# A change to a kernel

A Trainium2 kernel in Tile for eight cores. Each change is traced through the code before it is run; then its result is given, and at the end why.

## The inputs

From the reference program:

~~~python
kernel_name = 'mk_seq_preln_d1_jaxref_r2_4bee9c'
~~~

The reference program's inputs, by name, type and shape, before any split over the cores:

~~~text
L0_attn_x: bfloat16 [8, 1024, 512]
L0_attn_in_proj_w: bfloat16 [2048, 512]
L0_attn_conv_w: bfloat16 [1024, 1, 4]
L0_attn_conv_b: bfloat16 [1024]
L0_attn_x_proj_w: bfloat16 [33, 1024]
L0_attn_dt_w: bfloat16 [1024, 1]
L0_attn_dt_b: bfloat16 [1024]
L0_attn_A_log: bfloat16 [16]
L0_attn_D_param: bfloat16 [1024]
L0_attn_out_proj_w: bfloat16 [512, 1024]
L0_ffn_rhs: bfloat16 [512, 512]
~~~

## The kernel

This version passes the check below. Lines that stand in the diff are not repeated here, as marked.

~~~python
from contextlib import ExitStack
from concourse import bass, mybir
from concourse.kernels.custom_comms.mesh import tile_mesh_allgather_device
from concourse.masks import make_identity
# ... lines 5 to 10 stand in the diff
L = 1024
D = 512
DI = 1024
# ... lines 14 to 20 stand in the diff
    nc = tc.nc
    out = outs[0]
    es = ExitStack()
    const = es.enter_context(tc.tile_pool(name="const", bufs=1))
    big = es.enter_context(tc.tile_pool(name="big", bufs=1))
    psum = es.enter_context(tc.tile_pool(name="psum", bufs=4, space=bass.MemoryType.PSUM))
# ... lines 27 to 84 stand in the diff
        if flip[0]:
# ... lines 86 to 284 stand in the diff
            qT = po.tile([128, D], BF16, name="qT")
            nc.scalar.copy(out=qT[:], in_=pt[:, 0:D])
            pa2 = ps()
# ... lines 288 to 298 stand in the diff
~~~

## The check

Each version is built for the chip and then run in the instruction-level simulator with its race detector on. The run must end, and the outputs must be finite and agree with the reference within bounds. A version can fail by a data race, a semaphore race, a deadlock, NaN or inf, wrong values, a read of memory that it has not written, or a refusal by the build. The simulator fills memory that was never written with NaN and refuses most reads of bytes that still belong to an earlier tile. Tile gives a tile its slot at its first write; tiles of one tag take their slots in the order in which the code first writes them, while other ready work may be reordered; a deadlock over slots is found when the kernel is built.

## Change 1, to the kernel above

~~~diff
--- before.py
+++ after.py
@@ -5,6 +5,7 @@
 F32 = mybir.dt.float32
 BF16 = mybir.dt.bfloat16
 FP16 = mybir.dt.float16
+I32 = mybir.dt.int32
 ACT = mybir.ActivationFunctionType
 OP = mybir.AluOpType
 AX = mybir.AxisListType
@@ -14,7 +15,10 @@
 S = 16
 NCH = 8
 CLN = 23.02585092994046
+DEAD = 87.5
 MAGIC = 12582912.0
+RW = 2 * DI + 66
+TS = (16, 32, 64, 128)
 def input_shard_spec():
     return {"L0_attn_x": (("core_a", "core_b", "hbm"), None, None)}
 def kernel(tc, ins, outs):
@@ -27,58 +31,65 @@
     def ps(dtype=F32):
         n = 1024 if dtype == F32 else 2048
         return psum.tile([128, n], dtype, tag="ps", name="ps")
+    x_sb = big.tile([128, NCH, D], BF16, name="x_sb")
+    xv = ins["L0_attn_x"].rearrange("o (c p) d -> p (o c) d", p=128)
+    xcT = big.tile([128, 8, L], BF16, name="xcT")
+    szT = big.tile([128, 8, L], BF16, name="szT")
+    du = big.tile([128, NCH, RW], BF16, name="du")
+    woT = big.tile([128, 8, D], BF16, name="woT")
+    rq = big.tile([128, 4, D], BF16, name="rq")
+    rsb = big.tile([128, D], F32, name="rsb")
+    yT = big.tile([128, 8, L], BF16, name="yT")
+    wraw = du[:].rearrange("p c w -> p (c w)")[:, 0:16 * D].rearrange("p (b d) -> p b d", d=D)
+    xn = szT[:, 0:4, :].rearrange("p a (b d) -> p (a b) d", d=D)
+    win_v = ins["L0_attn_in_proj_w"].rearrange("(b p) c -> p b c", p=128)
+    for q4 in range(4):
+        nc.sync.dma_start(out=x_sb[:, 2 * q4:2 * q4 + 2], in_=xv[:, 2 * q4:2 * q4 + 2])
+    for q4 in range(4):
+        nc.scalar.dma_start(out=wraw[:, 4 * q4:4 * q4 + 4], in_=win_v[:, 4 * q4:4 * q4 + 4])
     ident = const.tile([128, 128], BF16, name="ident")
     make_identity(nc, ident[:])
-    tri_inc = const.tile([128, 128], BF16, name="tri_inc")
-    tri_str = const.tile([128, 128], FP16, name="tri_str")
-    tri_inc16 = const.tile([128, 128], FP16, name="tri_inc16")
-    nc.gpsimd.memset(tri_inc[:], 1.0)
-    nc.gpsimd.affine_select(out=tri_inc[:], in_=tri_inc[:], pattern=[[1, 128]], compare_op=OP.is_ge,
-                            fill=0.0, base=0, channel_multiplier=-1)
-    nc.vector.tensor_copy(out=tri_inc16[:], in_=tri_inc[:])
-    nc.gpsimd.memset(tri_str[:], 1.0)
-    nc.gpsimd.affine_select(out=tri_str[:], in_=tri_str[:], pattern=[[1, 128]], compare_op=OP.is_ge,
-                            fill=0.0, base=-1, channel_multiplier=-1)
+    cb = const.tile([128, 2, 8], BF16, name="cb")
+    convw = const.tile([128, 8, 4], BF16, name="convw")
+    nc.gpsimd.dma_start(out=convw[:], in_=ins["L0_attn_conv_w"].rearrange("(b p) o k -> p b (o k)", p=128))
+    nc.gpsimd.dma_start(out=cb[:, 0, :], in_=ins["L0_attn_conv_b"].rearrange("(b p) -> p b", p=128))
+    nc.gpsimd.dma_start(out=cb[:, 1, :], in_=ins["L0_attn_D_param"].rearrange("(b p) -> p b", p=128))
+    xpraw = const.tile([33, DI], BF16, name="xpraw")
+    nc.sync.dma_start(out=xpraw[:], in_=ins["L0_attn_x_proj_w"][:, :])
+    a_raw = const.tile([128, S], BF16, name="a_raw")
+    nc.sync.dma_start(out=a_raw[:], in_=ins["L0_attn_A_log"][None, :].broadcast_to([128, S]))
+    dtw = const.tile([128, DI], BF16, name="dtw")
+    nc.sync.dma_start(out=dtw[:], in_=ins["L0_attn_dt_w"].rearrange("d o -> o d").broadcast_to([128, DI]))
+    dtb = const.tile([128, DI], BF16, name="dtb")
+    nc.sync.dma_start(out=dtb[:], in_=ins["L0_attn_dt_b"][None, :].broadcast_to([128, DI]))
+    convw_f = const.tile([128, 8, 4], F32, name="convw_f")
+    nc.vector.tensor_copy(out=convw_f[:], in_=convw[:])
+    cbf = const.tile([128, 2, 8], F32, name="cbf")
+    nc.vector.tensor_copy(out=cbf[:], in_=cb[:])
+    cln = const.tile([128, 1], F32, name="cln")
+    nc.vector.memset(cln[:], CLN)
+    tri_inc = const.tile([128, 4, 128], BF16, name="tri_inc")
+    tri_str = const.tile([128, 4, 128], FP16, name="tri_str")
+    tri_i16 = const.tile([128, 128], FP16, name="tri_i16")
+    for tile_, base in ((tri_inc, 0), (tri_str, -1)):
+        nc.gpsimd.memset(tile_[:], 1.0)
+        nc.gpsimd.affine_select(out=tile_[:], in_=tile_[:], pattern=[[0, 4], [1, 128]], compare_op=OP.is_ge,
+                                fill=0.0, base=base, channel_multiplier=-1)
+        for i, T in enumerate(TS[:3]):
+            nc.gpsimd.affine_select(out=tile_[:, i, :], in_=tile_[:, i, :], pattern=[[-T, 128 // T], [0, T]],
+                                    compare_op=OP.is_ge, fill=0.0, base=0, channel_multiplier=1)
+    nc.vector.tensor_copy(out=tri_i16[:], in_=tri_inc[:, 3, :])
     sel127 = const.tile([128, 128], BF16, name="sel127")
     nc.gpsimd.memset(sel127[:], 1.0)
     nc.gpsimd.affine_select(out=sel127[:], in_=sel127[:], pattern=[[0, 128]], compare_op=OP.is_ge,
                             fill=0.0, base=-127, channel_multiplier=1)
-    a_raw = const.tile([128, S], BF16, name="a_raw")
-    nc.sync.dma_start(out=a_raw[:], in_=ins["L0_attn_A_log"][None, :].broadcast_to([128, S]))
-    a_sc = const.tile([128, S], F32, name="a_sc")
-    nc.scalar.activation(a_sc[:], a_raw[:], ACT.Exp)
-    dtw = const.tile([128, DI], BF16, name="dtw")
-    nc.sync.dma_start(out=dtw[:], in_=ins["L0_attn_dt_w"].rearrange("d o -> o d").broadcast_to([128, DI]))
-    dtb = const.tile([128, DI], BF16, name="dtb")
-    nc.sync.dma_start(out=dtb[:], in_=ins["L0_attn_dt_b"][None, :].broadcast_to([128, DI]))
-    convw = const.tile([128, 8, 4], BF16, name="convw")
-    nc.sync.dma_start(out=convw[:], in_=ins["L0_attn_conv_w"].rearrange("(b p) o k -> p b (o k)", p=128))
-    convw_f = const.tile([128, 8, 4], F32, name="convw_f")
-    nc.vector.tensor_copy(out=convw_f[:], in_=convw[:])
-    cb = const.tile([128, 2, 8], BF16, name="cb")
-    nc.sync.dma_start(out=cb[:, 0, :], in_=ins["L0_attn_conv_b"].rearrange("(b p) -> p b", p=128))
-    nc.sync.dma_start(out=cb[:, 1, :], in_=ins["L0_attn_D_param"].rearrange("(b p) -> p b", p=128))
-    cbf = const.tile([128, 2, 8], F32, name="cbf")
-    nc.vector.tensor_copy(out=cbf[:], in_=cb[:])
-    xcT = big.tile([128, 8, L], BF16, name="xcT")
-    szT = big.tile([128, 8, L], BF16, name="szT")
-    x_sb = big.tile([128, NCH, D], BF16, name="x_sb")
-    nc.sync.dma_start(out=x_sb[:], in_=ins["L0_attn_x"].rearrange("o (c p) d -> p (o c) d", p=128))
-    woT = big.tile([128, 8, D], BF16, name="woT")
-    rq = big.tile([128, 4, D], BF16, name="rq")
-    rsb = big.tile([128, D], F32, name="rsb")
-    xp = big.tile([128, NCH, 33], F32, name="xp")
-    delta = big.tile([128, NCH, DI], BF16, name="delta")
-    u = big.tile([128, NCH, DI], BF16, name="u")
-    def transpose_blocks(dst_fn, src_fn, n, k_of):
-        i = 0
-        while i < n:
-            cnt = min(16, n - i)
-            p = ps(BF16)
-            for j in range(cnt):
-                nc.tensor.transpose(p[:, j * 128:(j + 1) * 128], src_fn(i + j), ident[:])
-            dst_fn(i, cnt, p)
-            i += cnt
+    ind = const.tile([128, NCH, 32], FP16, name="ind")
+    nc.gpsimd.memset(ind[:], 0.0)
+    for tl, T in enumerate(TS):
+        for c in range(NCH):
+            nc.vector.memset(ind[0:T, c, tl * 8 + c:tl * 8 + c + 1], 1.0)
+    id32 = const.tile([32, 32], F32, name="id32")
+    nc.vector.tensor_copy(out=id32[:], in_=ident[0:32, 0:32])
     flip = [0]
     def evac(dst, src):
         flip[0] ^= 1
@@ -86,199 +97,309 @@
             nc.vector.tensor_copy(out=dst, in_=src)
         else:
             nc.scalar.copy(out=dst, in_=src)
-    def layernorm_stats(pool, src, n, name):
-        st = pool.tile([128, n, 6], F32, name=name + "st", tag=name + "st")
-        mv = pool.tile([128, n, 2], F32, name=name + "mv", tag=name + "mv")
-        for c in range(n):
-            nc.vector.bn_stats(out=st[:, c, :], in_=src(c))
+    wk = es.enter_context(tc.tile_pool(name="wk", bufs=2))
+    pes = ExitStack()
+    pa = pes.enter_context(tc.tile_pool(name="pa", bufs=1))
+    xnT = pa.tile([128, 4, L], BF16, name="xnT")
+    winT = pa.tile([128, 4, 2 * DI], BF16, name="winT")
+    xpT = pa.tile([128, 8, 33], BF16, name="xpT")
+    diag = pa.tile([128, 8, 4, 128], BF16, name="diag")
+    xi = pa.tile([128, 8, L + 3], BF16, name="xi")
+    st = pa.tile([128, NCH, 6], F32, name="st")
+    mv = pa.tile([128, NCH, 2], F32, name="mv")
+    rs = pa.tile([128, NCH], F32, name="rs")
+    nc.vector.memset(xi[:, :, 0:3], 0.0)
+    def win_transposes(b):
+        p = ps(BF16)
+        for k in range(4):
+            for j in range(4):
+                nc.tensor.transpose(p[:, (k * 4 + j) * 128:(k * 4 + j + 1) * 128], wraw[:, b + j, k * 128:(k + 1) * 128], ident[:])
+        evac(winT[:, :, b * 128:(b + 4) * 128], p[:].rearrange("p (k t) -> p k t", k=4))
+    for g in range(2):
+        cs = slice(4 * g, 4 * g + 4)
+        for c in range(4 * g, 4 * g + 4):
+            nc.vector.bn_stats(out=st[:, c, :], in_=x_sb[:, c, :])
             nc.vector.bn_aggr(out=mv[:, c, :], in_=st[:, c, :])
-        rs = pool.tile([128, n], F32, name=name + "rs", tag=name + "rs")
-        nc.vector.tensor_scalar(out=rs[:], in0=mv[:, :, 1], scalar1=1e-5, scalar2=None, op0=OP.add)
-        nc.scalar.activation(rs[:], rs[:], ACT.Sqrt)
-        nc.vector.reciprocal(out=rs[:], in_=rs[:])
-        return mv, rs
-    with tc.tile_pool(name="pa", bufs=1) as pa:
-        mv, rs = layernorm_stats(pa, lambda c: x_sb[:, c, :], NCH, "ln1")
-        xn = pa.tile([128, NCH, D], BF16, name="xn")
-        for c in range(NCH):
+        nc.vector.tensor_scalar(out=rs[:, cs], in0=mv[:, cs, 1], scalar1=1e-5, scalar2=None, op0=OP.add)
+        nc.scalar.activation(rs[:, cs], rs[:, cs], ACT.Sqrt)
+        nc.vector.reciprocal(out=rs[:, cs], in_=rs[:, cs])
+        for c in range(4 * g, 4 * g + 4):
             nc.vector.tensor_scalar(out=xn[:, c, :], in0=x_sb[:, c, :], scalar1=mv[:, c, 0:1], scalar2=rs[:, c:c + 1],
                                     op0=OP.subtract, op1=OP.mult)
-        xnT = pa.tile([128, 4, L], BF16, name="xnT")
-        for cp in range(0, NCH, 4):
-            p = ps(BF16)
-            for c in range(4):
-                for k in range(4):
-                    nc.tensor.transpose(p[:, (k * 4 + c) * 128:(k * 4 + c + 1) * 128], xn[:, cp + c, k * 128:(k + 1) * 128], ident[:])
-            evac(xnT[:, :, cp * 128:(cp + 4) * 128], p[:].rearrange("p (k t) -> p k t", k=4))
-        winT = pa.tile([128, 4, 2 * DI], BF16, name="winT")
-        wraw = pa.tile([128, 16, D], BF16, name="wraw")
-        nc.sync.dma_start(out=wraw[:, 0:8], in_=ins["L0_attn_in_proj_w"][0:DI, :].rearrange("(b p) c -> p b c", p=128))
-        nc.scalar.dma_start(out=wraw[:, 8:16], in_=ins["L0_attn_in_proj_w"][DI:2 * DI, :].rearrange("(b p) c -> p b c", p=128))
-        for b in range(0, 16, 4):
-            p = ps(BF16)
-            for k in range(4):
-                for j in range(4):
-                    nc.tensor.transpose(p[:, (k * 4 + j) * 128:(k * 4 + j + 1) * 128], wraw[:, b + j, k * 128:(k + 1) * 128], ident[:])
-            evac(winT[:, :, b * 128:(b + 4) * 128], p[:].rearrange("p (k t) -> p k t", k=4))
-        xpraw = pa.tile([33, DI], BF16, name="xpraw")
-        nc.sync.dma_start(out=xpraw[:], in_=ins["L0_attn_x_proj_w"][:, :])
-        xpT = pa.tile([128, 8, 33], BF16, name="xpT")
         p = ps(BF16)
-        for k in range(8):
-            nc.tensor.transpose(p[:, k * 34:k * 34 + 33], xpraw[:, k * 128:(k + 1) * 128], ident[0:33, 0:33])
-        nc.vector.tensor_copy(out=xpT[:], in_=p[:, 0:8 * 34].rearrange("p (k t) -> p k t", t=34)[:, :, 0:33])
-        woraw = pa.tile([128, 4, DI], BF16, name="woraw")
-        nc.scalar.dma_start(out=woraw[:], in_=ins["L0_attn_out_proj_w"].rearrange("(b p) d -> p b d", p=128))
-        for k0 in range(0, 8, 4):
-            p = ps(BF16)
-            for k in range(4):
-                for b in range(4):
-                    nc.tensor.transpose(p[:, (k * 4 + b) * 128:(k * 4 + b + 1) * 128], woraw[:, b, (k0 + k) * 128:(k0 + k + 1) * 128], ident[:])
-            evac(woT[:, k0:k0 + 4, :], p[:].rearrange("p (k t) -> p k t", k=4))
-        rraw = pa.tile([128, 4, D], BF16, name="rraw")
-        nc.scalar.dma_start(out=rraw[:], in_=ins["L0_ffn_rhs"].rearrange("(b p) d -> p b d", p=128))
-        rT = pa.tile([128, 4, D], BF16, name="rT")
-        p = ps(BF16)
-        for n in range(4):
-            for b in range(4):
-                nc.tensor.transpose(p[:, (n * 4 + b) * 128:(n * 4 + b + 1) * 128], rraw[:, b, n * 128:(n + 1) * 128], ident[:])
-        evac(rT[:], p[:].rearrange("p (k t) -> p k t", k=4))
-        rsc = pa.tile([128, 4], F32, name="rsc")
-        nc.vector.tensor_reduce(out=rsc[:], in_=rT[:], axis=AX.X, op=OP.max, apply_absolute_value=True)
-        nc.vector.tensor_scalar(out=rsc[:], in0=rsc[:], scalar1=1e-12, scalar2=1.0 / 127.0, op0=OP.max, op1=OP.mult)
-        rin = pa.tile([128, 4], F32, name="rin")
-        nc.vector.reciprocal(out=rin[:], in_=rsc[:])
-        rqf = pa.tile([128, 4, D], F32, name="rqf")
-        rqT = pa.tile([128, 4, D], BF16, name="rqT")
-        for n in range(4):
-            nc.vector.tensor_scalar(out=rqf[:, n, :], in0=rT[:, n, :], scalar1=rin[:, n:n + 1], scalar2=MAGIC, op0=OP.mult, op1=OP.add)
-            nc.vector.tensor_scalar(out=rqT[:, n, :], in0=rqf[:, n, :], scalar1=-MAGIC, scalar2=None, op0=OP.add)
-        p = ps(BF16)
-        for k in range(4):
-            for n in range(4):
-                nc.tensor.transpose(p[:, (k * 4 + n) * 128:(k * 4 + n + 1) * 128], rqT[:, n, k * 128:(k + 1) * 128], ident[:])
-        evac(rq[:], p[:].rearrange("p (k t) -> p k t", k=4))
-        scr = nc.dram_tensor("rscale_scr", [4, 128], F32)
-        nc.sync.dma_start(out=scr[:, :].rearrange("n p -> p n"), in_=rsc[:])
-        nc.sync.dma_start(out=rsb[:], in_=scr[:, :].rearrange("n p -> (n p)")[None, :].broadcast_to([128, D]))
-        diag = pa.tile([128, 32, 128], BF16, name="diag")
-        for i in range(32):
-            nc.gpsimd.tensor_scalar(out=diag[:, i, :], in0=ident[:], scalar1=convw_f[:, i // 4, i % 4:i % 4 + 1], scalar2=0.0,
-                                    op0=OP.mult, op1=OP.add)
-        xi = pa.tile([128, 8, L + 3], BF16, name="xi")
-        nc.vector.memset(xi[:, :, 0:3], 0.0)
-        for b in range(8):
-            p = ps()
-            for h in range(2):
-                for k in range(4):
-                    nc.tensor.matmul(p[:, h * 512:(h + 1) * 512], winT[:, k, b * 128:(b + 1) * 128], xnT[:, k, h * 512:(h + 1) * 512],
-                                     start=(k == 0), stop=(k == 3))
+        for c in range(4):
+            for k in range(4):
+                nc.tensor.transpose(p[:, (k * 4 + c) * 128:(k * 4 + c + 1) * 128], xn[:, 4 * g + c, k * 128:(k + 1) * 128], ident[:])
+        evac(xnT[:, :, g * 512:(g + 1) * 512], p[:].rearrange("p (k t) -> p k t", k=4))
+        win_transposes(4 * g)
+    p = ps(BF16)
+    for k in range(8):
+        nc.tensor.transpose(p[:, k * 34:k * 34 + 33], xpraw[:, k * 128:(k + 1) * 128], ident[0:33, 0:33])
+    nc.vector.tensor_copy(out=xpT[:], in_=p[:, 0:8 * 34].rearrange("p (k t) -> p k t", t=34)[:, :, 0:33])
+    DVE_CONV = (1, 3, 6)
+    for b in range(8):
+        if b not in DVE_CONV:
+            for t in range(4):
+                nc.gpsimd.tensor_scalar(out=diag[:, b, t, :], in0=ident[:], scalar1=convw_f[:, b, t:t + 1], scalar2=0.0,
+                                        op0=OP.mult, op1=OP.add)
+    dD = const.tile([128, 8, 128], BF16, name="dD")
+    for b in range(8):
+        nc.gpsimd.tensor_scalar(out=dD[:, b, :], in0=ident[:], scalar1=cbf[:, 1, b:b + 1], scalar2=0.0, op0=OP.mult, op1=OP.add)
+    def xi_mm(b):
+        p = ps()
+        for h in range(2):
+            for k in range(4):
+                nc.tensor.matmul(p[:, h * 512:(h + 1) * 512], winT[:, k, b * 128:(b + 1) * 128], xnT[:, k, h * 512:(h + 1) * 512],
+                                 start=(k == 0), stop=(k == 3))
+        if b in DVE_CONV:
+            nc.scalar.copy(out=xi[:, b, 3:], in_=p[:])
+        else:
             evac(xi[:, b, 3:], p[:])
+    def conv(b):
+        if b in DVE_CONV:
+            acc = wk.tile([128, DI], F32, name="zd", tag="zd", bufs=1)
+            nc.vector.tensor_scalar(out=acc[:], in0=xi[:, b, 0:L], scalar1=convw_f[:, b, 0:1], scalar2=None, op0=OP.mult)
+            for t in range(1, 4):
+                nc.vector.scalar_tensor_tensor(out=acc[:], in0=xi[:, b, t:t + L], scalar=convw_f[:, b, t:t + 1], in1=acc[:],
+                                               op0=OP.mult, op1=OP.add)
+            src = acc[:]
+        else:
             p2 = ps()
             for h in range(2):
                 for t in range(4):
-                    nc.tensor.matmul(p2[:, h * 512:(h + 1) * 512], diag[:, b * 4 + t, :], xi[:, b, h * 512 + t:h * 512 + t + 512],
+                    nc.tensor.matmul(p2[:, h * 512:(h + 1) * 512], diag[:, b, t, :], xi[:, b, h * 512 + t:h * 512 + t + 512],
                                      start=(t == 0), stop=(t == 3))
-            nc.scalar.activation(xcT[:, b, :], p2[:], ACT.Silu, bias=cbf[:, 0, b:b + 1])
-        for b in range(8):
-            p = ps()
-            for h in range(2):
-                for k in range(4):
-                    nc.tensor.matmul(p[:, h * 512:(h + 1) * 512], winT[:, k, DI + b * 128:DI + (b + 1) * 128], xnT[:, k, h * 512:(h + 1) * 512],
-                                     start=(k == 0), stop=(k == 3))
-            nc.scalar.activation(szT[:, b, :], p[:], ACT.Silu)
+            src = p2[:]
+        nc.scalar.activation(xcT[:, b, :], src, ACT.Silu, bias=cbf[:, 0, b:b + 1])
+    for b in range(8):
+        xi_mm(b)
+        if b:
+            conv(b - 1)
+        if b == 3:
+            win_transposes(8)
+        if b == 6:
+            win_transposes(12)
+    conv(7)
+    a_sc = const.tile([128, S], F32, name="a_sc")
+    amin = const.tile([128, 1], F32, name="amin")
+    bc = [du[:, c, 2 * DI:RW].bitcast(F32) for c in range(NCH)]
+    for c in range(NCH):
         p = ps()
-        for c in range(NCH):
-            for k in range(8):
-                nc.tensor.matmul(p[:, c * 64:c * 64 + 33], xcT[:, k, c * 128:(c + 1) * 128], xpT[:, k, :], start=(k == 0), stop=(k == 7))
-        nc.vector.tensor_copy(out=xp[:], in_=p[:, 0:512].rearrange("p (c t) -> p c t", t=64)[:, :, 0:33])
-        for c in range(NCH):
-            zd = pa.tile([128, DI], F32, name="zd", bufs=2)
-            nc.vector.scalar_tensor_tensor(out=zd[:], in0=dtw[:], scalar=xp[:, c, 0:1], in1=dtb[:], op0=OP.mult, op1=OP.add)
-            nc.scalar.activation(delta[:, c, :], zd[:], ACT.Softplus)
-            p = ps(BF16)
-            for k in range(8):
-                nc.tensor.transpose(p[:, k * 128:(k + 1) * 128], xcT[:, k, c * 128:(c + 1) * 128], ident[:])
-            nc.vector.tensor_tensor(out=u[:, c, :], in0=p[:, 0:1024], in1=delta[:, c, :], op=OP.mult)
-    ypool = es.enter_context(tc.tile_pool(name="ypool", bufs=1))
-    yT = ypool.tile([128, 8, L], F32, name="yT")
-    for b in range(8):
-        nc.gpsimd.tensor_scalar(out=yT[:, b, :], in0=xcT[:, b, :], scalar1=cbf[:, 1, b:b + 1], scalar2=0.0, op0=OP.mult, op1=OP.add)
-    wes = ExitStack()
-    wk = wes.enter_context(tc.tile_pool(name="wk", bufs=2))
-    def state_pass(s):
+        for k in range(8):
+            nc.tensor.matmul(p[:, 0:33], xcT[:, k, c * 128:(c + 1) * 128], xpT[:, k, :], start=(k == 0), stop=(k == 7))
+        nc.vector.tensor_copy(out=bc[c], in_=p[:, 0:33])
+        zd = wk.tile([128, DI], F32, name="zd", tag="zd", bufs=1)
+        nc.vector.scalar_tensor_tensor(out=zd[:], in0=dtw[:], scalar=bc[c][:, 0:1], in1=dtb[:], op0=OP.mult, op1=OP.add)
+        nc.scalar.activation(du[:, c, 0:DI], zd[:], ACT.Softplus)
+    nc.scalar.activation(a_sc[:], a_raw[:], ACT.Exp)
+    nc.vector.tensor_reduce(out=amin[:], in_=a_sc[:, 1:S], axis=AX.X, op=OP.min)
+    for c in range(NCH):
+        p = ps(BF16)
+        for k in range(8):
+            nc.tensor.transpose(p[:, k * 128:(k + 1) * 128], xcT[:, k, c * 128:(c + 1) * 128], ident[:])
+        nc.vector.tensor_tensor(out=du[:, c, DI:2 * DI], in0=p[:, 0:1024], in1=du[:, c, 0:DI], op=OP.mult)
+    fl = ps()
+    for c in range(NCH):
+        mm = wk.tile([128, DI], FP16, name="m", tag="m")
+        nc.vector.tensor_scalar(out=mm[:], in0=du[:, c, 0:DI], scalar1=amin[:, 0:1], scalar2=CLN, op0=OP.mult, op1=OP.min)
+        for h in range(2):
+            nc.tensor.matmul(fl[0:32, h * 512:(h + 1) * 512], ind[:, c, :], mm[:, h * 512:(h + 1) * 512], start=(c == 0), stop=(c == 7))
+    fmin = const.tile([32, 1], F32, name="fmin")
+    nc.vector.tensor_reduce(out=fmin[:], in_=fl[0:32, :], axis=AX.X, op=OP.min)
+    ft = ps()
+    nc.tensor.matmul(ft[0:1, 0:32], fmin[:], id32[:], start=True, stop=True)
+    fv = const.tile([1, 8], F32, name="fv")
+    nc.vector.tensor_reduce(out=fv[:, 0:1], in_=ft[0:1, 0:8], axis=AX.X, op=OP.min)
+    nc.vector.tensor_reduce(out=fv[:, 1:3], in_=ft[0:1, 8:16].rearrange("p (a b) -> p a b", b=4), axis=AX.X, op=OP.min)
+    nc.vector.tensor_reduce(out=fv[:, 3:7], in_=ft[0:1, 16:24].rearrange("p (a b) -> p a b", b=2), axis=AX.X, op=OP.min)
+    nc.vector.tensor_reduce(out=fv[:, 7:8], in_=ft[0:1, 24:32], axis=AX.X, op=OP.min)
+    fi = const.tile([1, 8], I32, name="fi")
+    nc.vector.tensor_scalar(out=fi[:], in0=fv[:], scalar1=DEAD, scalar2=None, op0=OP.is_ge)
+    def decay(dl, uu, s, tr, use_act):
+        m = wk.tile([128, DI], FP16, name="m", tag="m")
+        nc.vector.tensor_scalar(out=m[:], in0=dl, scalar1=a_sc[:, s:s + 1], scalar2=CLN, op0=OP.mult, op1=OP.min)
+        q = ps()
+        for h in range(2):
+            nc.tensor.matmul(q[:, h * 512:(h + 1) * 512], tri_str[:, tr, :], m[:, h * 512:(h + 1) * 512], start=True, stop=True)
+        P = wk.tile([128, DI], BF16, name="P", tag="P")
+        nc.scalar.activation(P[:], q[:], ACT.Exp, scale=-1.0)
+        R = wk.tile([128, DI], BF16, name="R", tag="R")
+        qc = wk.tile([128, DI], FP16, name="qc", tag="qc")
+        if use_act:
+            nc.scalar.activation(qc[:], q[:], ACT.Relu, scale=-1.0, bias=cln[:, 0:1])
+            nc.scalar.activation(R[:], qc[:], ACT.Exp, scale=-1.0, bias=cln[:, 0:1])
+        else:
+            nc.vector.tensor_scalar(out=qc[:], in0=q[:], scalar1=CLN, scalar2=None, op0=OP.min)
+            nc.scalar.activation(R[:], qc[:], ACT.Exp)
+        V = wk.tile([128, DI], BF16, name="V", tag="V")
+        nc.gpsimd.tensor_tensor(out=V[:], in0=R[:], in1=uu, op=OP.mult)
+        return m, P, V
+    def mix(P, V, b_col, tr):
+        tb = wk.tile([128, 128], BF16, name="tb", tag="tb")
+        nc.gpsimd.tensor_scalar(out=tb[:], in0=tri_inc[:, tr, :], scalar1=b_col, scalar2=0.0, op0=OP.mult, op1=OP.add)
+        w = ps()
+        for h in range(2):
+            nc.tensor.matmul(w[:, h * 512:(h + 1) * 512], tb[:], V[:, h * 512:(h + 1) * 512], start=True, stop=True)
+        X = wk.tile([128, DI], BF16, name="X", tag="X")
+        nc.vector.tensor_tensor(out=X[:], in0=w[:], in1=P[:], op=OP.mult)
+        return X
+    def cdiag(c_col):
+        dc = wk.tile([128, 128], BF16, name="dc", tag="dc")
+        nc.scalar.activation(dc[:], ident[:], ACT.Copy, scale=c_col)
+        return dc
+    def state_pass(s, first):
         hprev = None
         for c in range(NCH):
-            m = wk.tile([128, DI], FP16, name="m")
-            nc.vector.tensor_scalar(out=m[:], in0=delta[:, c, :], scalar1=a_sc[:, s:s + 1], scalar2=CLN, op0=OP.mult, op1=OP.min)
-            tb = wk.tile([128, 128], BF16, name="tb")
-            nc.gpsimd.tensor_scalar(out=tb[:], in0=tri_inc[:], scalar1=xp[:, c, 1 + s:2 + s], scalar2=0.0, op0=OP.mult, op1=OP.add)
-            dc = wk.tile([128, 128], BF16, name="dc")
-            nc.gpsimd.tensor_scalar(out=dc[:], in0=ident[:], scalar1=xp[:, c, 17 + s:18 + s], scalar2=0.0, op0=OP.mult, op1=OP.add)
-            q = ps()
-            for h in range(2):
-                nc.tensor.matmul(q[:, h * 512:(h + 1) * 512], tri_str[:], m[:, h * 512:(h + 1) * 512], start=True, stop=True)
-            P = wk.tile([128, DI], BF16, name="P")
-            nc.scalar.activation(P[:], q[:], ACT.Exp, scale=-1.0)
-            R = wk.tile([128, DI], BF16, name="R")
-            qc = wk.tile([128, DI], FP16, name="qc")
-            nc.vector.tensor_scalar(out=qc[:], in0=q[:], scalar1=CLN, scalar2=None, op0=OP.min)
-            nc.scalar.activation(R[:], qc[:], ACT.Exp)
-            V = wk.tile([128, DI], BF16, name="V")
-            nc.vector.tensor_tensor(out=V[:], in0=R[:], in1=u[:, c, :], op=OP.mult)
-            w = ps()
-            for h in range(2):
-                nc.tensor.matmul(w[:, h * 512:(h + 1) * 512], tb[:], V[:, h * 512:(h + 1) * 512], start=True, stop=True)
-            X = wk.tile([128, DI], BF16, name="X")
-            nc.vector.tensor_tensor(out=X[:], in0=w[:], in1=P[:], op=OP.mult)
-            if hprev is not None:
+            m, P, V = decay(du[:, c, 0:DI], du[:, c, DI:2 * DI], s, 3, False)
+            X = mix(P, V, bc[c][:, 1 + s:2 + s], 3)
+            dc = cdiag(bc[c][:, 17 + s:18 + s])
+            if c:
                 qi = ps()
                 for h in range(2):
-                    nc.tensor.matmul(qi[:, h * 512:(h + 1) * 512], tri_inc16[:], m[:, h * 512:(h + 1) * 512], start=True, stop=True)
-                Ai = wk.tile([128, DI], BF16, name="Ai")
+                    nc.tensor.matmul(qi[:, h * 512:(h + 1) * 512], tri_i16[:], m[:, h * 512:(h + 1) * 512], start=True, stop=True)
+                Ai = wk.tile([128, DI], BF16, name="Ai", tag="Ai")
                 nc.scalar.activation(Ai[:], qi[:], ACT.Exp, scale=-1.0)
                 hb = ps()
                 for h in range(2):
                     nc.tensor.matmul(hb[:, h * 512:(h + 1) * 512], sel127[:], hprev[:, h * 512:(h + 1) * 512], start=True, stop=True)
-                F = wk.tile([128, DI], BF16, name="F")
-                nc.vector.tensor_tensor(out=F[:], in0=hb[:], in1=Ai[:], op=OP.mult)
-                H = wk.tile([128, DI], BF16, name="H")
-                nc.vector.tensor_tensor(out=H[:], in0=X[:], in1=F[:], op=OP.add)
+                nc.vector.tensor_tensor(out=Ai[:], in0=hb[:], in1=Ai[:], op=OP.mult)
+                H = wk.tile([128, DI], BF16, name="H", tag="H")
+                nc.vector.tensor_tensor(out=H[:], in0=X[:], in1=Ai[:], op=OP.add)
             else:
                 H = X
             hprev = H
             y = ps()
             for b in range(8):
-                nc.tensor.matmul(y[:, b * 128:(b + 1) * 128], H[:, b * 128:(b + 1) * 128], dc[:], start=True, stop=True)
-            nc.vector.tensor_tensor(out=yT[:, :, c * 128:(c + 1) * 128], in0=y[:].rearrange("p (b t) -> p b t", b=8),
-                                    in1=yT[:, :, c * 128:(c + 1) * 128], op=OP.add)
-    for s in range(S):
-        state_pass(s)
-    wes.close()
-    with tc.tile_pool(name="post", bufs=2) as po:
-        gT = po.tile([128, 8, L], BF16, name="gT", bufs=1)
-        for b in range(8):
-            nc.vector.tensor_tensor(out=gT[:, b, :], in0=yT[:, b, :], in1=szT[:, b, :], op=OP.mult)
-        res = po.tile([128, NCH, D], BF16, name="res", bufs=1)
-        for c in range(NCH):
+                nc.tensor.matmul(y[:, b * 128:(b + 1) * 128], H[:, b * 128:(b + 1) * 128], dc[:], start=True, stop=not first)
+                if first:
+                    nc.tensor.matmul(y[:, b * 128:(b + 1) * 128], dD[:, b, :], xcT[:, b, c * 128:(c + 1) * 128], start=False, stop=True)
+            yv = yT[:, :, c * 128:(c + 1) * 128]
+            if first:
+                nc.scalar.copy(out=yv, in_=y[:].rearrange("p (b t) -> p b t", b=8))
+            else:
+                nc.vector.tensor_tensor(out=yv, in0=y[:].rearrange("p (b t) -> p b t", b=8), in1=yv, op=OP.add)
+    state_pass(0, True)
+    for b in range(8):
+        p = ps()
+        for h in range(2):
+            for k in range(4):
+                nc.tensor.matmul(p[:, h * 512:(h + 1) * 512], winT[:, k, DI + b * 128:DI + (b + 1) * 128], xnT[:, k, h * 512:(h + 1) * 512],
+                                 start=(k == 0), stop=(k == 3))
+        th = wk.tile([128, L], BF16, name="th", tag="th")
+        nc.scalar.activation(th[:], p[:], ACT.Tanh, scale=0.5)
+        nc.vector.scalar_tensor_tensor(out=szT[:, b, :], in0=th[:], scalar=1.0, in1=p[:], op0=OP.add, op1=OP.mult)
+    pes.close()
+    with tc.tile_pool(name="lb", bufs=1, reuse_waits="tile") as lb:
+        woraw = lb.tile([128, 4, DI], BF16, name="woraw")
+        nc.sync.dma_start(out=woraw[:], in_=ins["L0_attn_out_proj_w"].rearrange("(b p) d -> p b d", p=128))
+        rraw = lb.tile([128, 4, D], BF16, name="rraw")
+        nc.sync.dma_start(out=rraw[:], in_=ins["L0_ffn_rhs"].rearrange("(b p) d -> p b d", p=128))
+        for k0 in range(0, 8, 4):
+            p = ps(BF16)
+            for k in range(4):
+                for b in range(4):
+                    nc.tensor.transpose(p[:, (k * 4 + b) * 128:(k * 4 + b + 1) * 128], woraw[:, b, (k0 + k) * 128:(k0 + k + 1) * 128], ident[:])
+            nc.scalar.mul(out=woT[:, k0:k0 + 4, :], in_=p[:].rearrange("p (k t) -> p k t", k=4), mul=0.5)
+        rT = lb.tile([128, 4, D], BF16, name="rT")
+        p = ps(BF16)
+        for n in range(4):
+            for b in range(4):
+                nc.tensor.transpose(p[:, (n * 4 + b) * 128:(n * 4 + b + 1) * 128], rraw[:, b, n * 128:(n + 1) * 128], ident[:])
+        nc.scalar.copy(out=rT[:], in_=p[:].rearrange("p (k t) -> p k t", k=4))
+        rsc = lb.tile([128, 4], F32, name="rsc")
+        nc.vector.tensor_reduce(out=rsc[:], in_=rT[:], axis=AX.X, op=OP.max, apply_absolute_value=True)
+        nc.vector.tensor_scalar(out=rsc[:], in0=rsc[:], scalar1=1e-12, scalar2=1.0 / 127.0, op0=OP.max, op1=OP.mult)
+        rin = lb.tile([128, 4], F32, name="rin")
+        nc.vector.reciprocal(out=rin[:], in_=rsc[:])
+        rqf = lb.tile([128, 4, D], F32, name="rqf")
+        for n in range(4):
+            nc.gpsimd.tensor_scalar(out=rqf[:, n, :], in0=rT[:, n, :], scalar1=rin[:, n:n + 1], scalar2=MAGIC, op0=OP.mult, op1=OP.add)
+        rqT = lb.tile([128, 4, D], BF16, name="rqT")
+        nc.gpsimd.tensor_scalar(out=rqT[:], in0=rqf[:], scalar1=-MAGIC, scalar2=1.0, op0=OP.add, op1=OP.mult)
+        p = ps(BF16)
+        for k in range(4):
+            for n in range(4):
+                nc.tensor.transpose(p[:, (k * 4 + n) * 128:(k * 4 + n + 1) * 128], rqT[:, n, k * 128:(k + 1) * 128], ident[:])
+        nc.scalar.copy(out=rq[:], in_=p[:].rearrange("p (k t) -> p k t", k=4))
+        scr = nc.dram_tensor("rscale_scr", [4, 128], F32)
+        nc.sync.dma_start(out=scr[:, :].rearrange("n p -> p n"), in_=rsc[:])
+        nc.sync.dma_start(out=rsb[:], in_=scr[:, :].rearrange("n p -> (n p)")[None, :].broadcast_to([128, D]))
+    res_ = ExitStack()
+    rows = res_.enter_context(tc.tile_pool(name="rows", bufs=1))
+    def gather(T, c0):
+        n = 128 // T
+        t = rows.tile([128, RW], BF16, name=f"row{T}_{c0}", tag=f"row{T}_{c0 if T < 64 else (c0 // 2) % 2}")
+        for i in range(n):
+            nc.sync.dma_start(out=t[i * T:(i + 1) * T, :].bitcast(F32), in_=du[0:T, c0 + i, :].bitcast(F32))
+        return t
+    def unit(T, c0, row=None):
+        tr = TS.index(T)
+        n = 128 // T
+        r = du[:, c0, :] if T == 128 else row[:]
+        dl, uu, b_c = r[:, 0:DI], r[:, DI:2 * DI], r[:, 2 * DI:RW].bitcast(F32)
+        y = ps()
+        for s in range(1, S):
+            _, P, V = decay(dl, uu, s, tr, s % 4 == 0)
+            X = mix(P, V, b_c[:, 1 + s:2 + s], tr)
+            dc = cdiag(b_c[:, 17 + s:18 + s])
+            for b in range(8):
+                nc.tensor.matmul(y[:, b * 128:(b + 1) * 128], X[:, b * 128:(b + 1) * 128], dc[:], start=(s == 1 and b % 4 == 0), stop=(s == S - 1),
+                                 skip_group_check=True)
+        for i in range(n):
+            yv = yT[:, :, (c0 + i) * 128:(c0 + i) * 128 + T]
+            nc.vector.tensor_tensor(out=yv, in0=y[:].rearrange("p (b t) -> p b t", b=8)[:, :, i * T:(i + 1) * T], in1=yv, op=OP.add)
+    row16 = gather(16, 0)
+    row32 = [gather(32, 0), gather(32, 4)]
+    vals = [nc.values_load(fi[0:1, i:i + 1], min_val=0, max_val=1, skip_runtime_bounds_check_because="comparison result") for i in range(8)]
+    def half(h):
+        with tc.If(vals[1 + h] == 1) as cb_:
+            unit(32, 4 * h, row32[h])
+        with cb_.Else():
+            for p_ in range(2):
+                c0 = 4 * h + 2 * p_
+                with tc.If(vals[3 + 2 * h + p_] == 1) as cc_:
+                    unit(64, c0, gather(64, c0))
+                with cc_.Else():
+                    unit(128, c0)
+                    unit(128, c0 + 1)
+    with tc.If(vals[7] == 1) as cf:
+        with tc.If(vals[0] == 1) as ca:
+            unit(16, 0, row16)
+        with ca.Else():
+            half(0)
+            half(1)
+    with cf.Else():
+        for s in range(1, S):
+            state_pass(s, False)
+    res_.close()
+    po = es.enter_context(tc.tile_pool(name="post", bufs=2))
+    for hh in range(2):
+        for c in range(4 * hh, 4 * hh + 4):
+            cs = slice(c * 128, (c + 1) * 128)
+            nc.vector.tensor_tensor(out=szT[:, :, cs], in0=yT[:, :, cs], in1=szT[:, :, cs], op=OP.mult)
             p = ps()
             for k in range(8):
-                nc.tensor.matmul(p[:, 0:D], gT[:, k, c * 128:(c + 1) * 128], woT[:, k, :], start=(k == 0), stop=(k == 7))
+                nc.tensor.matmul(p[:, 0:D], szT[:, k, cs], woT[:, k, :], start=(k == 0), stop=False)
+            nc.tensor.matmul(p[:, 0:D], ident[:], x_sb[:, c, :], start=False, stop=True)
             x1 = po.tile([128, D], F32, name="x1")
-            nc.vector.tensor_tensor(out=x1[:], in0=p[:, 0:D], in1=x_sb[:, c, :], op=OP.add)
-            mv2, rs2 = layernorm_stats(po, lambda _: x1[:], 1, "ln2")
-            xn2 = po.tile([128, D], F32, name="xn2")
-            nc.vector.tensor_scalar(out=xn2[:], in0=x1[:], scalar1=mv2[:, 0, 0:1], scalar2=rs2[:, 0:1], op0=OP.subtract, op1=OP.mult)
-            am = po.tile([128, 1], F32, name="am")
-            nc.vector.tensor_reduce(out=am[:], in_=xn2[:], axis=AX.X, op=OP.max, apply_absolute_value=True)
-            ls = po.tile([128, 1], F32, name="ls")
-            nc.vector.tensor_scalar(out=ls[:], in0=am[:], scalar1=1e-12, scalar2=1.0 / 127.0, op0=OP.max, op1=OP.mult)
-            li = po.tile([128, 1], F32, name="li")
-            nc.vector.reciprocal(out=li[:], in_=ls[:])
+            sm = po.tile([128, 8], F32, name="sm")
+            nc.scalar.activation(x1[:], p[:, 0:D], ACT.Copy, accum_out=sm[:, 0:1])
+            nc.vector.tensor_scalar(out=sm[:, 1:2], in0=sm[:, 0:1], scalar1=-1.0 / D, scalar2=None, op0=OP.mult)
+            xm = po.tile([128, D], F32, name="xm")
+            nc.vector.tensor_scalar(out=xm[:], in0=x1[:], scalar1=sm[:, 1:2], scalar2=None, op0=OP.add)
+            sq = po.tile([128, D], F32, name="sq")
+            nc.scalar.activation(sq[:], xm[:], ACT.Square, accum_out=sm[:, 2:3])
+            nc.vector.tensor_reduce(out=sm[:, 4:5], in_=xm[:], axis=AX.X, op=OP.max, apply_absolute_value=True)
+            nc.vector.tensor_scalar(out=sm[:, 3:4], in0=sm[:, 2:3], scalar1=1.0 / D, scalar2=1e-5, op0=OP.mult, op1=OP.add)
+            nc.scalar.activation(sm[:, 3:4], sm[:, 3:4], ACT.Sqrt)
+            nc.vector.reciprocal(out=sm[:, 3:4], in_=sm[:, 3:4])
+            nc.vector.tensor_scalar(out=sm[:, 5:6], in0=sm[:, 4:5], scalar1=sm[:, 3:4], scalar2=1e-12, op0=OP.mult, op1=OP.max)
+            nc.vector.tensor_scalar(out=sm[:, 5:6], in0=sm[:, 5:6], scalar1=1.0 / 127.0, scalar2=None, op0=OP.mult)
+            nc.vector.reciprocal(out=sm[:, 6:7], in_=sm[:, 5:6])
             qf = po.tile([128, D], F32, name="qf")
-            nc.vector.tensor_scalar(out=qf[:], in0=xn2[:], scalar1=li[:, 0:1], scalar2=MAGIC, op0=OP.mult, op1=OP.add)
+            nc.vector.tensor_scalar(out=qf[:], in0=xm[:], scalar1=sm[:, 3:4], scalar2=sm[:, 6:7], op0=OP.mult, op1=OP.mult)
             qb = po.tile([128, D], BF16, name="qb")
-            nc.vector.tensor_scalar(out=qb[:], in0=qf[:], scalar1=-MAGIC, scalar2=None, op0=OP.add)
+            nc.vector.tensor_scalar(out=qb[:], in0=qf[:], scalar1=MAGIC, scalar2=-MAGIC, op0=OP.add, op1=OP.add)
             pt = ps(BF16)
             for k in range(4):
                 nc.tensor.transpose(pt[:, k * 128:(k + 1) * 128], qb[:, k * 128:(k + 1) * 128], ident[:])
@@ -288,11 +409,10 @@
             for k in range(4):
                 nc.tensor.matmul(pa2[:, 0:D], qT[:, k * 128:(k + 1) * 128], rq[:, k, :], start=(k == 0), stop=(k == 3))
             t1 = po.tile([128, D], F32, name="t1")
-            nc.vector.scalar_tensor_tensor(out=t1[:], in0=pa2[:, 0:D], scalar=ls[:, 0:1], in1=rsb[:], op0=OP.mult, op1=OP.mult)
-            nc.vector.tensor_tensor(out=res[:, c, :], in0=t1[:], in1=x1[:], op=OP.add)
-        every = po.tile([128, 8, D], BF16, name="every", bufs=2)
-        for c in range(NCH):
+            nc.vector.scalar_tensor_tensor(out=t1[:], in0=pa2[:, 0:D], scalar=sm[:, 5:6], in1=rsb[:], op0=OP.mult, op1=OP.mult)
+            res = po.tile([128, D], BF16, name="res", bufs=4)
+            nc.gpsimd.tensor_tensor(out=res[:], in0=t1[:], in1=x1[:], op=OP.add)
             every = po.tile([128, 8, D], BF16, name="every", bufs=2)
-            tile_mesh_allgather_device(tc, every[:], res[:, c, :], "R p f -> S p R f", replica_groups=[list(range(8))])
+            tile_mesh_allgather_device(tc, every[:], res[:], "R p f -> S p R f", replica_groups=[list(range(8))])
             nc.sync.dma_start(out=out[:, c * 128:(c + 1) * 128, :].rearrange("r p d -> p r d"), in_=every[:])
     es.close()
~~~

### Trace

1. Hunks in order.
 - Constants: `I32`, `DEAD`, `RW = 2114`, `TS`.
 - Set-up: `big` now holds `du` and a BF16 `yT`. `wraw` is a view of `du`, and `xn` is a view of `szT`. Masks become `[128, 4, 128]`; `ind` and `id32` are new.
 - Front: layernorm in two groups, `win_transposes`, convolution split between PE and DVE, `dD`.
 - Scan: `bc` inside `du`, flags `fi`, and `decay`/`mix`/`cdiag`/`state_pass`/`unit` with nested `tc.If`.
 - Gate by Tanh, with weights moved to pool `lb`; `rows` pool.
 - Tail: residual through the PE, statistics in `sm`, per-chunk `res` with bufs=4.

2. SBUF space is close, so it is added in bytes per partition.
 - const: 256+32+64+2048+32+2048+2048+128+64+32+1024+1024+256+256+512+128+2048+64+32+32+32+32 = 12192.
 - big: 8192+16384+16384+33824+8192+4096+2048+16384 = 105504.
 - wk: `zd` 4096, eight two-slot tags at 4096 = 32768, `tb` and `dc` 1024, `th` 4096, giving 41984.
 - pa: 8192+16384+544+8192+16448+192+64+32 = 50048.
 - Sum: 209728. The Trainium skill's SBUF page gives 224 KiB less a 16 KiB scratch, about 212992, so 3264 remain.
 - After `pes.close()`, `lb` takes about 28.7 KB, `rows` five tags at about 4.2 KB, and `post` about 45 KB. Each is under pa's 50048.

3. Do the aliases clobber live data? `wraw` covers elements 0..8191 of `du`, while `du` is first written as delta and `bc` after `conv(7)`. The last `wraw` readers are `win_transposes(8)` at b=3 and `win_transposes(12)` at b=6. Both precede those writes in the code and touch the same tile, so a WAR edge exists where their bytes overlap. `xn` is `szT[:, 0:4]`, 4096 elements = 8*512. It is read by transposes in groups 0 and 1, and `szT` is next written by the gate after `state_pass(0, True)`. `xi_mm(b)` for b=0..7 needs winT columns 0..1023, filled by `win_transposes(0)` and `(4)`; columns 1024..2047 are used only by the gate.

4. Is all of `du` written before `gather` reads it? Per c, `bc[c]` writes elements 2048..2113, Softplus writes 0..1023, and the product writes 1024..2047. A row is 4228 bytes and column 2048 is at byte 4096, so the F32 views are 4-byte aligned, 33 elements for `bc` and 1057 for the DMA. For T=16, i=0..7 fills partitions 0..127; T=32 has four pieces and T=64 two. The full row tile is written. `p[:, 0:33]` supplies the 33 values of each `bc`.

5. Masks. Before blocking, `tri_str` keeps t-p-1>=0. The second select keeps p-T*block>=0, with pattern `[[-T, 128 // T], [0, T]]`, 128 values per row. For T=16, column 20 (block 1) keeps p=16..19: block diagonal, exclusive. Index 3 (T=128) is left unblocked, matching `tr=3` in `state_pass`. The pattern has two dims against one free dim of the slice; the counts agree (8*16=128). The Trainium skill does not say more.

6. Flags. `ind[0:T, c, tl*8+c]` sums min(delta*amin, CLN) over the first T rows of chunk c into row tl*8+c of `fl`. Eight accumulating matmuls per bank run with start at c=0 only. `ft = fmin.T @ id32` has K=32, M=1, N=32. `fv` takes columns 0..7, 8..15 by fours, 16..23 by twos and 24..31, filling all eight entries before `fi` reads them. `half(1)`, p_=1 uses `vals[6]` and c0=6; `fv[6]` is chunks 6 and 7. The indices agree.

7. Is the shortcut numerically the same scan? For s>=1 the rate is at least `amin`, so a set flag means the exclusive sum at t>=T is at least 87.5 for every channel. There P is about e^-87.5, while R is capped at e^23; X is of order e^-60 and may be skipped. For the carry, row 127's exclusive sum is at least 87.5-23.03=64.5, so `hprev` is about e^-41 against outputs of order one. Without flag 7 the old carried pass runs. s=0 always takes it.

8. PSUM bits in `unit`. `y` is two banks, blocks 0..3 and 4..7. At s=1 start falls on b=0 and b=4; b=1..3 and 5..7 find bits cleared and overwrite, as the skill's PSUM page allows for disjoint columns. s=2..15 accumulate. Could b=1 precede b=0? The matmuls of one bank write one tile, `y`, so Tile gives them queue order as traced, and the PE completes matmuls in program order. In `state_pass(0, True)` each b does a start, then the `dD` add, before the next start. `y` is one tile, so Tile keeps this order in the queue for the matmuls of one bank, and the matmul that reads `dD` waits for it. The previous block is complete before bits are cleared.

9. PSUM slots: four of two banks. `unit` holds `y` from s=1 while q and w cycle through the other three. `fl` is held with no other ps tile first written in its loop. `state_pass` frees q, w, qi, hb and y in sequence. In wk, X at c=0 serves as hprev and is released by `hb` at c=1, before c=2 needs its slot; H follows the same rhythm. No cycle appears.

10. Operand legality. GpSimd ops use only SBUF, among them `V`, `tb`, `diag`, `dD`, `rqf`, `rqT`, `res`. DVE ops take at most one PSUM tensor: the gate has `th` and `p`; `X` has `w` and `P`. `cdiag` uses Copy with a [128,1] F32 scale, a pointer operand the ScalarE page allows. `Relu(-q+CLN)` then `Exp(-qc+CLN)` gives e^min(q,CLN), equal to the other branch. No argument overflows: P's exponent is at most 0, R's at most about 23.

11. Gate and tail. (tanh(z/2)+1)*z is 2*silu(z), and `woT` carries `mul=0.5`. The residual enters p by `ident` before stop. `sm` columns: 0 accum, 1, 2 accum, 4, 3, 5, 6, each written before its reader. `qb` adds and subtracts MAGIC in one FP32 instruction, rounding to an integer. BF16 `yT` loses some precision, with one add after the first write in the fast paths and fifteen in the fallback. The check's bounds are not shown; the final int8-style quantisation is coarser than this.

12. Branches and collectives. Cores may choose different branches, but no collective stands inside an If. `fi` is written once and `values_load` reads it after. `row64` tags reused by `half(0)` and `half(1)` are ordered by tile tracking. `every` keeps two slots; `res` has four and is consumed by the gather call, whose inner code is not printed.

13. Weighing: no certain fault was found. The riskiest new access is the F32 DMA of `du[0:T, c0 + i, :]`, closed by the three writes of step 4 covering all 2114 elements. The remaining doubts are a builder refusal (the two-dim select pattern, 3264 spare bytes) and precision of BF16 `yT`. The forecast is a pass.

Verdict before the run: it passes the check (chance of passing: 72 in 100).

### Result

The version passed the check.

## Why change 1 passed

A near version produced NaN or inf:

~~~text
concourse.bass_interp.WorkerFailure: Worker process crashed during simulation: 1 (exit code 1), 2 (exit code 1), 3 (exit code 1), 4 (exit code 1), 5 (exit code 1), 6 (exit code 1), 7 (exit code 1), 8 (exit code 1)
Worker 1 raised bass_rust.NonfiniteError: du_106 has 1 nan elements, 0.002956480605487228%
(The other workers' errors are in this exception's `raised`, and on stderr.)
~~~

From that version to this one:

~~~diff
--- before.py
+++ after.py
@@ -331,5 +331,5 @@
         t = rows.tile([128, RW], BF16, name=f"row{T}_{c0}", tag=f"row{T}_{c0 if T < 64 else (c0 // 2) % 2}")
         for i in range(n):
-            nc.sync.dma_start(out=t[i * T:(i + 1) * T, :], in_=du[0:T, c0 + i, :])
+            nc.sync.dma_start(out=t[i * T:(i + 1) * T, :].bitcast(F32), in_=du[0:T, c0 + i, :].bitcast(F32))
         return t
     def unit(T, c0, row=None):
~~~

The easiest place to break was `gather`, because a row of `du` mixes dtypes. Columns 0 to 2047 are BF16 delta and product. Columns 2048 to 2113 hold 33 F32 values, written through `bc = [du[:, c, 2 * DI:RW].bitcast(F32) ...]`.

Read as BF16, each F32 word splits in two. One half is its low mantissa bits, which can happen to spell a NaN although the F32 value is finite.

The near version copied `in_=du[0:T, c0 + i, :]` as BF16, and the simulator reported `du_106 has 1 nan elements, 0.002956480605487228%`. One element at that share means 33824 elements, which is 16 × 2114: one T=16 piece of `gather(16, 0)`. The chunk and column are not named. A NaN in delta or in the product would stop the run or reach the outputs, since `state_pass(0, True)` reads both; a NaN in the upper half of a tail word would still be NaN as F32. The version with the F32 view passed, so a low half in the last 66 columns is what remains.

Viewing both sides as F32 prevents this. The 33 words are seen as the finite values they are. Each BF16 pair becomes an F32 word whose exponent comes from one finite BF16 element, so it is finite too. The row is 1057 whole words, the tail starts at byte 4096, and the bytes copied are the same.

The message states no rule; that a transfer's elements are tested for non-finite values in the dtype of its view follows from it together with a repair that moves the same bytes. `unit` takes the tail back through `.bitcast(F32)`.

On a chip. No chip run of this version is shown, and a pass in the simulator leaves that open.

The trace in hindsight. The forecast was right, but its main closure gives only half of the reason. Step 4 decided it: it proved the row fully written and the F32 views aligned at 1057 words, without asking why the copy is F32.

Step 13 is wrong to treat full writes as enough in "closed by the three writes of step 4 covering all 2114 elements": the near version has the same three writes and still crashed. The writes keep never-written NaN out of the copy; the `.bitcast(F32)` on both sides keeps out the NaN that one half of a finite F32 word can spell.

The space sums recount to 209728 and 3264 bytes.

The pass settles step 13's doubts: the two-dimension select pattern built, the pools fit, and BF16 `yT` stayed within the check's bounds. Step 12 rested on unprinted collective code, which raised nothing in this run.

To carry over. When F32 values are packed into a BF16 tile and a DMA copies the whole row, check the dtype of the copy's view as well as that every byte was written: halves of finite F32 words can read as NaN.
